# Re-laid-out weight tiles (matrix-major instead of slice-major) for raw, high and low parts, with a new matmul order in the down projection

A Trainium2 kernel in raw Bass, reviewed for correctness before it was run.

## The reference

~~~python
import numpy as np
import jax
import jax.numpy as jnp
def _softmax(x, axis=-1):
    return jax.nn.softmax(x, axis=axis)
def _gelu(x):
    return jax.nn.gelu(x, approximate=True)
def _silu(x):
    return jax.nn.silu(x)
def _sigmoid(x):
    return jax.nn.sigmoid(x)
def _layernorm(x, axis=-1, eps=1e-05):
    m = jnp.mean(x, axis=axis, keepdims=True)
    v = jnp.var(x, axis=axis, keepdims=True)
    return (x - m) / jnp.sqrt(v + eps)
def _scatter_add(tgt, idx, src, axis=0):
    return tgt.at[idx].add(src)
def _segment_sum(src, seg, n):
    return jax.ops.segment_sum(src, seg, n)
kernel_name = 'mk_cond_resid_d1_seqx_r8_4de8da'
def setup_inputs(seed: int=0):
    np.random.seed(seed)
    _w = jnp.asarray
    def _rec_inputs():
        import jax
        import jax.numpy as jnp
        _rk = jax.random.key(seed)
        x = -0.0005207 + 1.001 * jax.random.normal(jax.random.fold_in(_rk, 1), (8, 128, 128), jnp.float32)
        _lenS = 128 - jax.random.randint(jax.random.fold_in(_rk, 7), (8,), 0, max(1, 128 // 4) + 1, jnp.int32)
        _lenS2 = 128 - jax.random.randint(jax.random.fold_in(_rk, 8), (8,), 0, max(1, 128 // 4) + 1, jnp.int32)
        fside_Bx8_0 = jax.random.uniform(jax.random.fold_in(_rk, 11), (8, 8), jnp.float32, 0.0, 0.556406)
        condB_sharedgateprob = jax.random.uniform(jax.random.fold_in(_rk, 12), (8,), jnp.float32, 0.0, 0.794948)
        return (x, fside_Bx8_0, condB_sharedgateprob)
    x, fside_Bx8_0, condB_sharedgateprob = _rec_inputs()
    def _L0_cond_setup():
        import jax, jax.numpy as jnp
        import numpy as np
        E, B, S, D, F = (8, 2, 128, 128, 512)
        key = jax.random.key(seed)
        ks = jax.random.split(key, 9)
        sc_d = 1.0 / np.sqrt(D)
        sc_f = 1.0 / np.sqrt(F)
        hidden_states = jax.random.normal(ks[0], (B, S, D), dtype=jnp.float32)
        gating_probs = jax.nn.softmax(jax.random.normal(ks[1], (B, E), dtype=jnp.float32), axis=-1)
        shared_gate_prob = jax.nn.sigmoid(jax.random.normal(ks[2], (B, 1), dtype=jnp.float32))
        Wg = jax.random.normal(ks[3], (E, D, F), dtype=jnp.float32) * sc_d
        Wu = jax.random.normal(ks[4], (E, D, F), dtype=jnp.float32) * sc_d
        Wd = jax.random.normal(ks[5], (E, F, D), dtype=jnp.float32) * sc_f
        Sg = jax.random.normal(ks[6], (D, F), dtype=jnp.float32) * sc_d
        Su = jax.random.normal(ks[7], (D, F), dtype=jnp.float32) * sc_d
        Sd = jax.random.normal(ks[8], (F, D), dtype=jnp.float32) * sc_f
        return {'hidden_states': hidden_states, 'gating_probs': gating_probs, 'shared_gate_prob': shared_gate_prob, 'Wg': Wg, 'Wu': Wu, 'Wd': Wd, 'Sg': Sg, 'Su': Su, 'Sd': Sd}
    _L0_cond_all = _L0_cond_setup()
    _L0_cond_in = {k: v for k, v in _L0_cond_all.items() if k in ('Wg', 'Wu', 'Wd', 'Sg', 'Su', 'Sd')}
    del _L0_cond_all
    return {'x': x, 'fside_Bx8_0': fside_Bx8_0, 'condB_sharedgateprob': condB_sharedgateprob, 'L0_cond_Wg': _L0_cond_in['Wg'], 'L0_cond_Wu': _L0_cond_in['Wu'], 'L0_cond_Wd': _L0_cond_in['Wd'], 'L0_cond_Sg': _L0_cond_in['Sg'], 'L0_cond_Su': _L0_cond_in['Su'], 'L0_cond_Sd': _L0_cond_in['Sd']}
def reference(x, fside_Bx8_0, condB_sharedgateprob, L0_cond_Wg, L0_cond_Wu, L0_cond_Wd, L0_cond_Sg, L0_cond_Su, L0_cond_Sd):
    import jax
    import jax.numpy as jnp
    def _L0_cond_ref(hidden_states, gating_probs, shared_gate_prob, Wg, Wu, Wd, Sg, Su, Sd):
        import jax, jax.numpy as jnp
        import numpy as np
        E, B, S, D, F = (8, 2, 128, 128, 512)
        h = hidden_states
        g = jnp.einsum('bsd,edf->ebsf', h, Wg)
        u = jnp.einsum('bsd,edf->ebsf', h, Wu)
        expert_outs = jnp.einsum('ebsf,efd->ebsd', jax.nn.silu(g) * u, Wd)
        expert_output = jnp.einsum('be,ebsd->bsd', gating_probs, expert_outs)
        shared = jnp.einsum('bsf,fd->bsd', jax.nn.silu(h @ Sg) * (h @ Su), Sd)
        sg = shared_gate_prob[:, :, None]
        return (1.0 - sg) * expert_output + sg * shared
    x = x + _L0_cond_ref(x, fside_Bx8_0, condB_sharedgateprob[:, None], L0_cond_Wg, L0_cond_Wu, L0_cond_Wd, L0_cond_Sg, L0_cond_Su, L0_cond_Sd)
    return x
_drawn_inputs = setup_inputs
def setup_inputs(seed=0):
    import zlib
    import numpy as np
    out = dict(_drawn_inputs(seed))
    spreads = {}
    factors = {}
    for name, (base, spread) in spreads.items():
        noise = np.random.default_rng([zlib.crc32(name.encode()), seed]).standard_normal(out[name].shape)
        drawn = base * np.exp(spread * noise) if base else spread * noise
        out[name] = jnp.asarray(drawn.astype(out[name].dtype))
    for name, factor in factors.items():
        out[name] = (out[name] * factor).astype(out[name].dtype)
    return out
~~~

## The kernel before

This version passed the check below.

~~~python
from contextlib import ExitStack
import concourse.bass as bass
from concourse import mybir
FP32 = mybir.dt.float32
FP32R = mybir.dt.float32r
BF16 = mybir.dt.bfloat16
ALU = mybir.AluOpType
ACT = mybir.ActivationFunctionType
P = 128
HALVES = 2
LAG = 2
BANKS = 2
HB = 4
GATE, UP, DOWN = range(3)
DMA = 16
WARM_UP = 7
def build(nc, x, gates, shared_gate, Wg, Wu, Wd, Sg, Su, Sd, out):
    B, S, D = x.shape
    E, _, F = Wg.shape
    assert S == P and D == P and F % P == 0
    NF = F // P
    UNITS = NF * HALVES
    HBATCH = B // HALVES
    N = HBATCH * S
    PAIRS = E // 2
    LAST = (E + 1) * UNITS - 1
    PIECES = [(0, 0, HBATCH), (1, 0, HBATCH // 2), (1, HBATCH // 2, HBATCH // 2)]
    PREPARE = [("slice", 0), ("half", 0)] + [("slice", n) for n in range(1, NF)] + [("half", 1)]
    FIRST_LO = [(UP, 0, 1), (UP, 1, NF), (DOWN, 0, NF)]
    assert E % 2 == 0 and UNITS % HB == 0 and UNITS % BANKS == 0 and LAG == BANKS and UNITS == LAG + len(PREPARE)
    ctx = ExitStack()
    with ctx:
        def sbuf(name, shape, dtype):
            return ctx.enter_context(nc.sbuf_tensor(name, shape, dtype))
        def sem(name):
            return ctx.enter_context(nc.semaphore(name))
        x_nat = sbuf("x_nat", [P, B, D], FP32)
        x_t = sbuf("x_t", [P, HALVES, N], FP32)
        x_hi = sbuf("x_hi", [P, HALVES, N], FP32R)
        x_lo = sbuf("x_lo", [P, HALVES, N], FP32R)
        xs_nat = sbuf("xs_nat", [P, HBATCH, D], FP32)
        xs = sbuf("xs", [P, HALVES, N], FP32)
        xs_hi = [sbuf(f"xs_hi{i}", [P, HALVES, N], FP32R) for i in range(2)]
        xs_lo = [sbuf(f"xs_lo{i}", [P, HALVES, N], FP32R) for i in range(2)]
        w_raw = [sbuf(f"w_raw{i}", [P, NF, 3, P], FP32) for i in range(2)]
        w_hi = [sbuf(f"w_hi{i}", [P, NF, 3, P], FP32R) for i in range(2)]
        w_lo = [sbuf(f"w_lo{i}", [P, NF, 3, P], FP32R) for i in range(2)]
        silu = [sbuf(f"silu{i}", [P, N], FP32) for i in range(BANKS)]
        h_hi = [sbuf(f"h_hi{i}", [P, N], FP32R) for i in range(HB)]
        h_lo = [sbuf(f"h_lo{i}", [P, N], FP32R) for i in range(HB)]
        h_last = sbuf("h_last", [P, N], FP32)
        gates_sb = sbuf("gates_sb", [P, B, E], FP32)
        sg_sb = sbuf("sg_sb", [P, B], FP32)
        not_sg = sbuf("not_sg", [P, B], FP32)
        coef = sbuf("coef", [P, E + 1, B], FP32)
        ident = sbuf("ident", [P, P], FP32)
        zeros = sbuf("zeros", [P, N], BF16)
        table = sbuf("table", [P, 1], FP32)
        y_t = sbuf("y_t", [P, HALVES, N], FP32)
        out_sb = sbuf("out_sb", [P, B, D], FP32)
        def banks(name, n):
            return [ctx.enter_context(nc.psum_tensor(f"{name}{i}", [P, N], FP32)) for i in range(n)]
        y_ps = banks("y_ps", HALVES)
        g_ps = banks("g_ps", BANKS)
        u_ps = banks("u_ps", BANKS)
        h_ps = banks("h_ps", BANKS)
        back_ps = g_ps + u_ps[:1]
        x_loaded = [sem(f"x_loaded{h}") for h in range(HALVES)]
        sg_loaded = sem("sg_loaded")
        gates_loaded = sem("gates_loaded")
        first_w_loaded = [sem(f"first_w_loaded{k}") for k in range(3)]
        w_loaded = [sem(f"w_loaded{i}") for i in range(2)]
        zeros_set = sem("zeros_set")
        ident_zeroed = sem("ident_zeroed")
        ident_built = sem("ident_built")
        one_minus = sem("one_minus")
        coef_ready = sem("coef_ready")
        x_transposed = sem("x_transposed")
        xs_nat_done = sem("xs_nat_done")
        xs_transposed = sem("xs_transposed")
        x_hi_done = sem("x_hi_done")
        x_lo_done = sem("x_lo_done")
        x_t_done = sem("x_t_done")
        first_xs_done = sem("first_xs_done")
        first_xs_lo_done = sem("first_xs_lo_done")
        first_w_hi_done = sem("first_w_hi_done")
        first_gate_lo_done = sem("first_gate_lo_done")
        first_w_lo_done = sem("first_w_lo_done")
        xs_done = sem("xs_done")
        xs_hi_done = sem("xs_hi_done")
        xs_lo_done = sem("xs_lo_done")
        w_hi_done = sem("w_hi_done")
        w_lo_done = sem("w_lo_done")
        gate_done = sem("gate_done")
        up_done = sem("up_done")
        silu_done = sem("silu_done")
        hidden_done = sem("hidden_done")
        h_hi_done = sem("h_hi_done")
        h_lo_done = sem("h_lo_done")
        down_done = sem("down_done")
        y_copied = sem("y_copied")
        y_transposed = sem("y_transposed")
        out_ready = sem("out_ready")
        out_stored = sem("out_stored")
        x_view = x.rearrange("b s d -> s b d")
        out_view = out.rearrange("b s d -> s b d")
        def half(t, h):
            return t[:, h * HBATCH:(h + 1) * HBATCH, :]
        def in_slices(w):
            return w.rearrange("d (n j) -> d n j", j=P)
        def in_rows(w):
            return w.rearrange("(n p) d -> p n d", p=P)
        def f32(t):
            return t.bitcast(FP32)
        block = ctx.enter_context(nc.Block())
        @block.sync
        def _(sp):
            sp.dma_start(half(x_nat, 0), half(x_view, 0)).then_inc(x_loaded[0], DMA)
            sp.dma_start(w_raw[0][:, :, UP, :], in_slices(Su)).then_inc(first_w_loaded[UP], DMA)
            sp.dma_start(w_raw[0][:, :, DOWN, :], in_rows(Sd)).then_inc(first_w_loaded[DOWN], DMA)
            sp.dma_start(half(x_nat, 1), half(x_view, 1)).then_inc(x_loaded[1], DMA)
            def load_expert(r, buf):
                sp.dma_start(w_raw[buf][:, :, GATE, :], in_slices(Wg[r])).then_inc(w_loaded[buf], DMA)
                sp.dma_start(w_raw[buf][:, :, UP, :], in_slices(Wu[r])).then_inc(w_loaded[buf], DMA)
                sp.dma_start(w_raw[buf][:, :, DOWN, :], in_rows(Wd[r])).then_inc(w_loaded[buf], DMA)
            load_expert(0, 1)
            sp.wait_ge(first_w_hi_done, 3)
            sp.wait_ge(first_gate_lo_done, 1)
            sp.wait_ge(first_w_lo_done, len(FIRST_LO))
            load_expert(1, 0)
            with sp.Fori(0, PAIRS - 1) as i:
                sp.wait_ge(w_lo_done, 2 * NF * i + NF)
                load_expert(2 * i + 2, 1)
                sp.wait_ge(w_lo_done, 2 * NF * i + 2 * NF)
                load_expert(2 * i + 3, 0)
            for p, (h, a, n) in enumerate(PIECES):
                b = h * HBATCH + a
                sp.wait_ge(out_ready, p + 1)
                sp.dma_start(out_view[:, b:b + n, :], out_sb[:, b:b + n, :]).then_inc(out_stored, DMA)
            sp.wait_ge(out_stored, len(PIECES) * DMA)
        @block.gpsimd
        def _(pool):
            pool.dma_start(sg_sb[:, :], shared_gate.partition_broadcast(P)).then_inc(sg_loaded, DMA)
            pool.memset(ident[:, :], 0.0).then_inc(ident_zeroed, 1)
            pool.wait_ge(ident_zeroed, 1)
            pool.affine_select(out=ident[:, :], in_=ident[:, :], compare_op=ALU.not_equal, fill=1.0,
                               base=0, pattern=[[-1, P]], channel_multiplier=1).then_inc(ident_built, 1)
            pool.dma_start(gates_sb[:, :, :], gates.partition_broadcast(P)).then_inc(gates_loaded, DMA)
            for k, n, m in FIRST_LO:
                pool.wait_ge(first_w_hi_done, k + 1)
                pool.tensor_tensor(w_lo[0][:, n:m, k, :], w_raw[0][:, n:m, k, :],
                                   f32(w_hi[0][:, n:m, k, :]), ALU.subtract).then_inc(first_w_lo_done, 1)
            def tokens(h):
                pool.wait_ge(x_hi_done, h + 1)
                pool.wait_ge(x_lo_done, h + 1)
                pool.tensor_tensor(x_t[:, h, :], f32(x_hi[:, h, :]), f32(x_lo[:, h, :]), ALU.add)\
                    .then_inc(x_t_done, 1)
            def prepare(e, buf, halves_before, slices_before, second):
                for h in range(HALVES):
                    if not second:
                        tokens(h)
                        pool.wait_ge(x_t_done, h + 1)
                    pool.wait_ge(xs_hi_done, halves_before + h + 1)
                    if second:
                        pool.wait_ge(xs_lo_done, halves_before - HALVES + h + 1)
                    else:
                        pool.wait_ge(first_xs_lo_done, h + 1)
                    c = coef[:, e, h * HBATCH:(h + 1) * HBATCH]
                    pool.tensor_tensor(
                        xs[:, h, :].rearrange("p (b s) -> p b s", b=HBATCH),
                        x_t[:, h, :].rearrange("p (b s) -> p b s", b=HBATCH),
                        c.unsqueeze(2).to_broadcast([P, HBATCH, S]), ALU.mult).then_inc(xs_done, 1)
                def slice_lo(n):
                    pool.wait_ge(w_hi_done, slices_before + n + 1)
                    pool.tensor_tensor(w_lo[buf][:, n, :, :], w_raw[buf][:, n, :, :],
                                       f32(w_hi[buf][:, n, :, :]), ALU.subtract).then_inc(w_lo_done, 1)
                def half_lo(h):
                    pool.wait_ge(xs_hi_done, halves_before + HALVES + h + 1)
                    pool.tensor_tensor(xs_lo[buf][:, h, :], xs[:, h, :], f32(xs_hi[buf][:, h, :]),
                                       ALU.subtract).then_inc(xs_lo_done, 1)
                for kind, n in PREPARE:
                    (slice_lo if kind == "slice" else half_lo)(n)
            pool.wait_ge(coef_ready, 2)
            prepare(1, 1, 0, 0, second=False)
            with pool.Fori(0, PAIRS - 1) as i:
                for q in range(2):
                    prepare(2 * i + 2 + q, q, 2 * HALVES * i + HALVES * (q + 1),
                            2 * NF * i + NF * (q + 1), second=True)
            prepare(E, 0, HALVES * (E - 1), NF * (E - 1), second=True)
        @block.scalar
        def _(act):
            act.dma_start(w_raw[0][:, :, GATE, :], in_slices(Sg)).then_inc(first_w_loaded[GATE], DMA)
            act.wait_ge(zeros_set, 1)
            act.activation(table[:, :], zeros[:, 0:1], ACT.Silu)
            def first_hi(k):
                act.wait_ge(first_w_loaded[k], DMA)
                act.activation(w_hi[0][:, :, k, :], w_raw[0][:, :, k, :], ACT.Copy)\
                   .then_inc(first_w_hi_done, 1)
            def first_x_hi(h):
                act.wait_ge(x_transposed, h + 1)
                act.activation(x_hi[:, h, :], y_ps[h][:, :], ACT.Copy).then_inc(x_hi_done, 1)
            def first_xs_hi(h):
                act.wait_ge(first_xs_done if h else xs_transposed, 1)
                act.activation(xs_hi[0][:, h, :], xs[:, h, :] if h else h_ps[0][:, :], ACT.Copy)\
                   .then_inc(xs_hi_done, 1)
            first_hi(GATE)
            first_x_hi(0)
            first_xs_hi(0)
            first_hi(UP)
            first_hi(DOWN)
            def xs_hi_half(h, buf, halves_before):
                act.wait_ge(xs_done, halves_before + h + 1)
                act.activation(xs_hi[buf][:, h, :], xs[:, h, :], ACT.Copy).then_inc(xs_hi_done, 1)
            def w_hi_slice(n, buf, loads):
                act.wait_ge(w_loaded[buf], 3 * DMA * loads)
                act.activation(w_hi[buf][:, n, :, :], w_raw[buf][:, n, :, :], ACT.Copy)\
                   .then_inc(w_hi_done, 1)
            def silu_of(n, k, first=False):
                act.wait_ge(gate_done, n + 1)
                if not first:
                    act.wait_ge(hidden_done, n - BANKS + 1)
                act.activation(silu[k % BANKS][:, :], g_ps[k % BANKS][:, :], ACT.Silu)\
                   .then_inc(silu_done, 1)
            def hidden_hi(n, k, first=False):
                act.wait_ge(hidden_done, n + 1)
                if not first:
                    act.wait_ge(down_done, n - HB + 1)
                act.activation(h_hi[k % HB][:, :], h_ps[k % BANKS][:, :], ACT.Copy)\
                   .then_inc(h_hi_done, 1)
            def split_next(k, buf, halves_before, loads):
                kind, n = PREPARE[k - LAG]
                if kind == "slice":
                    w_hi_slice(n, buf, loads)
                else:
                    xs_hi_half(n, buf, halves_before)
            def routed_units(base, nxt):
                for k in range(UNITS):
                    silu_of(base + k, k)
                    if nxt is None and k == UNITS - 1:
                        sum_to_sbuf(0)
                    if nxt is not None and k == LAG:
                        act.wait_ge(down_done, base)
                    if nxt is not None and k >= LAG:
                        split_next(k, *nxt)
                    if nxt is not None or k < UNITS - 1:
                        hidden_hi(base + k, k)
            def sum_to_sbuf(p):
                h, a, n = PIECES[p]
                act.wait_ge(down_done, LAST + 1 - NF * (HALVES - 1 - h))
                act.activation(y_t[:, h, a * S:(a + n) * S], y_ps[h][:, a * S:(a + n) * S], ACT.Copy)\
                   .then_inc(y_copied, 1)
            for k in range(BANKS):
                silu_of(k, k, first=True)
            hidden_hi(0, 0, first=True)
            first_x_hi(1)
            hidden_hi(1, 1, first=True)
            for k in range(BANKS, UNITS):
                silu_of(k, k)
                if k == BANKS:
                    first_xs_hi(1)
                split_next(k, 1, 0, 1)
                hidden_hi(k, k, first=k < HB)
            with act.Fori(0, PAIRS - 1) as i:
                base = 2 * UNITS * i + UNITS
                routed_units(base, (0, 2 * HALVES * i + HALVES, i + 1))
                routed_units(base + UNITS, (1, 2 * HALVES * i + 2 * HALVES, i + 2))
            routed_units((E - 1) * UNITS, (0, (E - 1) * HALVES, PAIRS))
            routed_units(E * UNITS, None)
            for p in range(1, len(PIECES)):
                sum_to_sbuf(p)
        @block.vector
        def _(dve):
            dve.memset(zeros[:, :], 0.0).then_inc(zeros_set, 1)
            def batches(t):
                return t.rearrange("p (b s) -> p b s", b=HBATCH)
            def shared_coef(h):
                c = coef[:, 0, h * HBATCH:(h + 1) * HBATCH]
                return c.unsqueeze(2).to_broadcast([P, HBATCH, P])
            def first_x_lo(h):
                dve.wait_ge(x_hi_done, h + 1)
                dve.tensor_tensor(x_lo[:, h, :], y_ps[h][:, :], f32(x_hi[:, h, :]), ALU.subtract)\
                   .then_inc(x_lo_done, 1)
            dve.wait_ge(sg_loaded, DMA)
            dve.tensor_copy(coef[:, 0, :], sg_sb[:, :]).then_inc(coef_ready, 1)
            dve.tensor_scalar(not_sg[:, :], sg_sb[:, :], -1.0, 1.0, ALU.mult, ALU.add)\
               .then_inc(one_minus, 1)
            dve.wait_ge(coef_ready, 1)
            dve.wait_ge(x_loaded[0], DMA)
            dve.tensor_tensor(xs_nat[:, :, :], half(x_nat, 0), shared_coef(0), ALU.mult)\
               .then_inc(xs_nat_done, 1)
            dve.wait_ge(first_w_hi_done, GATE + 1)
            dve.tensor_tensor(w_lo[0][:, :, GATE, :], w_raw[0][:, :, GATE, :],
                              f32(w_hi[0][:, :, GATE, :]), ALU.subtract).then_inc(first_gate_lo_done, 1)
            first_x_lo(0)
            dve.wait_ge(xs_hi_done, 1)
            dve.tensor_tensor(xs_lo[0][:, 0, :], h_ps[0][:, :], f32(xs_hi[0][:, 0, :]), ALU.subtract)\
               .then_inc(first_xs_lo_done, 1)
            dve.wait_ge(gates_loaded, DMA)
            dve.wait_ge(one_minus, 1)
            dve.tensor_tensor(coef[:, 1:, :].rearrange("p e b -> p b e"), gates_sb[:, :, :],
                              not_sg[:, :].unsqueeze(2).to_broadcast([P, B, E]), ALU.mult)\
               .then_inc(coef_ready, 1)
            def hidden(n, k, first=False, to=None):
                dve.wait_ge(silu_done, n + 1)
                dve.wait_ge(up_done, n + 1)
                if not first:
                    dve.wait_ge(h_lo_done, n - BANKS + 1)
                dve.tensor_tensor((to or h_ps[k % BANKS])[:, :], silu[k % BANKS][:, :], u_ps[k % BANKS][:, :],
                                  ALU.mult).then_inc(hidden_done, 1)
            def hidden_lo(n, k):
                dve.wait_ge(h_hi_done, n + 1)
                dve.tensor_tensor(h_lo[k % HB][:, :], h_ps[k % BANKS][:, :], f32(h_hi[k % HB][:, :]),
                                  ALU.subtract).then_inc(h_lo_done, 1)
            hidden(0, 0, first=True)
            hidden(1, 1, first=True)
            hidden_lo(0, 0)
            first_x_lo(1)
            dve.tensor_tensor(batches(xs[:, 1, :]), batches(y_ps[1][:, :]), shared_coef(1),
                              ALU.mult).then_inc(first_xs_done, 1)
            for k in range(2, UNITS):
                hidden(k, k)
                hidden_lo(k - 1, k - 1)
                if k == 2:
                    dve.wait_ge(xs_hi_done, 2)
                    dve.wait_ge(first_xs_done, 1)
                    dve.tensor_tensor(xs_lo[0][:, 1, :], xs[:, 1, :], f32(xs_hi[0][:, 1, :]),
                                      ALU.subtract).then_inc(first_xs_lo_done, 1)
            with dve.Fori(1, E) as e:
                for k in range(UNITS):
                    hidden(UNITS * e + k, k)
                    hidden_lo(UNITS * e + k - 1, (k - 1) % UNITS)
            for k in range(UNITS - 1):
                hidden(UNITS * E + k, k)
                hidden_lo(UNITS * E + k - 1, (k - 1) % UNITS)
            hidden_lo(LAST - 1, UNITS - 2)
            hidden(LAST, UNITS - 1, to=h_last)
            for p, (h, a, n) in enumerate(PIECES):
                b = h * HBATCH + a
                dve.wait_ge(y_transposed, p + 1)
                dve.tensor_tensor(out_sb[:, b:b + n, :],
                                  back_ps[p][:, 0:n * D].rearrange("p (b d) -> p b d", b=n),
                                  x_nat[:, b:b + n, :], ALU.add).then_inc(out_ready, 1)
        @block.tensor
        def _(pe):
            pe.wait_ge(zeros_set, 1)
            for _ in range(WARM_UP):
                pe.matmul(g_ps[1][:, :], zeros[:, 0:P], zeros[:, :], start=True, stop=True)
            pe.wait_ge(ident_built, 1)
            def transpose(tokens, bank, first, done):
                for b in range(HBATCH):
                    last = pe.transpose(bank[:, b * S:(b + 1) * S], tokens[:, first + b, :],
                                        ident[:, :])
                last.then_inc(done, 1)
            def down(n, k, buf, begin=False):
                f, h = k % NF, k // NF
                hi, lo = w_hi[buf][:, f, DOWN, :], w_lo[buf][:, f, DOWN, :]
                pe.wait_ge(h_hi_done, n + 1)
                pe.matmul(y_ps[h][:, :], hi, h_hi[k % HB][:, :], start=begin, stop=False,
                          skip_group_check=True)
                pe.matmul(y_ps[h][:, :], lo, h_hi[k % HB][:, :], start=False, stop=False,
                          skip_group_check=True)
                pe.wait_ge(h_lo_done, n + 1)
                pe.matmul(y_ps[h][:, :], hi, h_lo[k % HB][:, :], start=False,
                          stop=f == NF - 1, skip_group_check=True)\
                  .then_inc(down_done, 1)
            def shared_gate_unit(k):
                f, h = k % NF, k // NF
                g = g_ps[k % BANKS]
                if k >= BANKS:
                    pe.wait_ge(silu_done, k - BANKS + 1)
                pe.wait_ge(first_w_hi_done, GATE + 1)
                pe.wait_ge(x_hi_done, h + 1)
                pe.matmul(g[:, :], w_hi[0][:, f, GATE, :], x_hi[:, h, :], start=True, stop=False)
                pe.wait_ge(first_gate_lo_done, 1)
                pe.matmul(g[:, :], w_lo[0][:, f, GATE, :], x_hi[:, h, :], start=False, stop=False)
                pe.wait_ge(x_lo_done, h + 1)
                pe.matmul(g[:, :], w_hi[0][:, f, GATE, :], x_lo[:, h, :], start=False, stop=True)\
                  .then_inc(gate_done, 1)
            def shared_up_unit(k):
                f, h = k % NF, k // NF
                u = u_ps[k % BANKS]
                if k >= BANKS:
                    pe.wait_ge(hidden_done, k - BANKS + 1)
                pe.wait_ge(first_w_hi_done, UP + 1)
                pe.wait_ge(xs_hi_done, h + 1)
                pe.matmul(u[:, :], w_hi[0][:, f, UP, :], xs_hi[0][:, h, :], start=True, stop=False)
                pe.wait_ge(first_xs_lo_done, h + 1)
                pe.matmul(u[:, :], w_hi[0][:, f, UP, :], xs_lo[0][:, h, :], start=False, stop=False)
                pe.wait_ge(first_w_lo_done, min(f, 1) + 1)
                pe.matmul(u[:, :], w_lo[0][:, f, UP, :], xs_hi[0][:, h, :], start=False, stop=True)\
                  .then_inc(up_done, 1)
            pe.wait_ge(x_loaded[0], DMA)
            transpose(x_nat, y_ps[0], 0, x_transposed)
            pe.wait_ge(xs_nat_done, 1)
            transpose(xs_nat, h_ps[0], 0, xs_transposed)
            for k in range(BANKS):
                shared_gate_unit(k)
            for k in range(BANKS):
                shared_up_unit(k)
            pe.wait_ge(x_loaded[1], DMA)
            transpose(x_nat, y_ps[1], HBATCH, x_transposed)
            for k in range(BANKS, UNITS):
                shared_gate_unit(k)
                shared_up_unit(k)
                if k == BANKS:
                    pe.wait_ge(first_w_hi_done, DOWN + 1)
                    pe.wait_ge(first_w_lo_done, len(FIRST_LO))
                down(k - LAG, k - LAG, 0, begin=(k - LAG) % NF == 0)
            def routed_expert(base, buf, halves_before, slices_before):
                for k in range(UNITS):
                    f, h = k % NF, k // NF
                    g, u = g_ps[k % BANKS], u_ps[k % BANKS]
                    if h == 0:
                        pe.wait_ge(w_lo_done, slices_before + f + 1)
                    if f == 0:
                        pe.wait_ge(xs_lo_done, halves_before + h + 1)
                    pe.wait_ge(silu_done, base + k - BANKS + 1)
                    hi, lo = w_hi[buf][:, f, GATE, :], w_lo[buf][:, f, GATE, :]
                    pe.matmul(g[:, :], hi, x_hi[:, h, :], start=True, stop=False)
                    pe.matmul(g[:, :], hi, x_lo[:, h, :], start=False, stop=False)
                    pe.matmul(g[:, :], lo, x_hi[:, h, :], start=False, stop=True).then_inc(gate_done, 1)
                    pe.wait_ge(hidden_done, base + k - BANKS + 1)
                    hi, lo = w_hi[buf][:, f, UP, :], w_lo[buf][:, f, UP, :]
                    pe.matmul(u[:, :], hi, xs_hi[buf][:, h, :], start=True, stop=False)
                    pe.matmul(u[:, :], hi, xs_lo[buf][:, h, :], start=False, stop=False)
                    pe.matmul(u[:, :], lo, xs_hi[buf][:, h, :], start=False, stop=True)\
                      .then_inc(up_done, 1)
                    down(base + k - LAG, (k - LAG) % UNITS, buf if k >= LAG else 1 - buf)
            with pe.Fori(0, PAIRS) as i:
                for q in range(2):
                    routed_expert(2 * UNITS * i + UNITS * (q + 1), 1 - q,
                                  2 * HALVES * i + HALVES * q, 2 * NF * i + NF * q)
            def transpose_back(p):
                h, a, n = PIECES[p]
                pe.wait_ge(y_copied, p + 1)
                for b in range(n):
                    last = pe.transpose(back_ps[p][:, b * D:(b + 1) * D],
                                        y_t[:, h, (a + b) * S:(a + b + 1) * S], ident[:, :])
                last.then_inc(y_transposed, 1)
            down(LAST - 1, UNITS - 2, 0)
            pe.wait_ge(hidden_done, LAST + 1)
            pe.matmul(y_ps[1][:, :], w_raw[0][:, NF - 1, DOWN, :], h_last[:, :], start=False, stop=True,
                      skip_group_check=True).then_inc(down_done, 1)
            for p in range(len(PIECES)):
                transpose_back(p)
_INS = ["x", "fside_Bx8_0", "condB_sharedgateprob", "L0_cond_Wg", "L0_cond_Wu", "L0_cond_Wd",
        "L0_cond_Sg", "L0_cond_Su", "L0_cond_Sd"]
def kernel(**inputs):
    import numpy as _np
    import concourse.bacc as _bacc
    from concourse import mybir as _mybir
    from concourse.bass_utils import run_bass_kernel_spmd as _run
    nc = _bacc.Bacc("TRN2", target_bir_lowering=False, num_devices=1)
    arrays, args = {}, []
    for name in _INS:
        a = _np.ascontiguousarray(inputs[name])
        arrays[f"in_{name}"] = a
        args.append(nc.dram_tensor(f"in_{name}", a.shape, _mybir.dt.from_np(a.dtype),
                                   kind="ExternalInput").ap())
    shape = arrays["in_x"].shape
    out = nc.dram_tensor("out", shape, _mybir.dt.float32, kind="ExternalOutput").ap()
    build(nc, *args, out)
    r = _run(nc, [arrays], core_ids=[0])
    return r.results[0]["out"]
~~~

## The change

The weight tiles `w_raw`, `w_hi` and `w_lo` become `[P, 3, NF, P]`, so each gate, up or down matrix occupies one contiguous 2 KiB run per partition. Each weight DMA then lands as a long run instead of four separate 512-byte pieces. In `down`, the low-part product is issued first, so the two products that use the high weights follow one another. The arithmetic, the three-term fp32r split and the semaphore protocol stay as they were.

~~~diff
--- before.py
+++ after.py
@@ -41,11 +41,11 @@
         xs_nat = sbuf("xs_nat", [P, HBATCH, D], FP32)
         xs = sbuf("xs", [P, HALVES, N], FP32)
         xs_hi = [sbuf(f"xs_hi{i}", [P, HALVES, N], FP32R) for i in range(2)]
         xs_lo = [sbuf(f"xs_lo{i}", [P, HALVES, N], FP32R) for i in range(2)]
-        w_raw = [sbuf(f"w_raw{i}", [P, NF, 3, P], FP32) for i in range(2)]
-        w_hi = [sbuf(f"w_hi{i}", [P, NF, 3, P], FP32R) for i in range(2)]
-        w_lo = [sbuf(f"w_lo{i}", [P, NF, 3, P], FP32R) for i in range(2)]
+        w_raw = [sbuf(f"w_raw{i}", [P, 3, NF, P], FP32) for i in range(2)]
+        w_hi = [sbuf(f"w_hi{i}", [P, 3, NF, P], FP32R) for i in range(2)]
+        w_lo = [sbuf(f"w_lo{i}", [P, 3, NF, P], FP32R) for i in range(2)]
         silu = [sbuf(f"silu{i}", [P, N], FP32) for i in range(BANKS)]
         h_hi = [sbuf(f"h_hi{i}", [P, N], FP32R) for i in range(HB)]
         h_lo = [sbuf(f"h_lo{i}", [P, N], FP32R) for i in range(HB)]
         h_last = sbuf("h_last", [P, N], FP32)
@@ -115,15 +115,15 @@
         block = ctx.enter_context(nc.Block())
         @block.sync
         def _(sp):
             sp.dma_start(half(x_nat, 0), half(x_view, 0)).then_inc(x_loaded[0], DMA)
-            sp.dma_start(w_raw[0][:, :, UP, :], in_slices(Su)).then_inc(first_w_loaded[UP], DMA)
-            sp.dma_start(w_raw[0][:, :, DOWN, :], in_rows(Sd)).then_inc(first_w_loaded[DOWN], DMA)
+            sp.dma_start(w_raw[0][:, UP, :, :], in_slices(Su)).then_inc(first_w_loaded[UP], DMA)
+            sp.dma_start(w_raw[0][:, DOWN, :, :], in_rows(Sd)).then_inc(first_w_loaded[DOWN], DMA)
             sp.dma_start(half(x_nat, 1), half(x_view, 1)).then_inc(x_loaded[1], DMA)
             def load_expert(r, buf):
-                sp.dma_start(w_raw[buf][:, :, GATE, :], in_slices(Wg[r])).then_inc(w_loaded[buf], DMA)
-                sp.dma_start(w_raw[buf][:, :, UP, :], in_slices(Wu[r])).then_inc(w_loaded[buf], DMA)
-                sp.dma_start(w_raw[buf][:, :, DOWN, :], in_rows(Wd[r])).then_inc(w_loaded[buf], DMA)
+                sp.dma_start(w_raw[buf][:, GATE, :, :], in_slices(Wg[r])).then_inc(w_loaded[buf], DMA)
+                sp.dma_start(w_raw[buf][:, UP, :, :], in_slices(Wu[r])).then_inc(w_loaded[buf], DMA)
+                sp.dma_start(w_raw[buf][:, DOWN, :, :], in_rows(Wd[r])).then_inc(w_loaded[buf], DMA)
             load_expert(0, 1)
             sp.wait_ge(first_w_hi_done, 3)
             sp.wait_ge(first_gate_lo_done, 1)
             sp.wait_ge(first_w_lo_done, len(FIRST_LO))
@@ -147,10 +147,10 @@
                                base=0, pattern=[[-1, P]], channel_multiplier=1).then_inc(ident_built, 1)
             pool.dma_start(gates_sb[:, :, :], gates.partition_broadcast(P)).then_inc(gates_loaded, DMA)
             for k, n, m in FIRST_LO:
                 pool.wait_ge(first_w_hi_done, k + 1)
-                pool.tensor_tensor(w_lo[0][:, n:m, k, :], w_raw[0][:, n:m, k, :],
-                                   f32(w_hi[0][:, n:m, k, :]), ALU.subtract).then_inc(first_w_lo_done, 1)
+                pool.tensor_tensor(w_lo[0][:, k, n:m, :], w_raw[0][:, k, n:m, :],
+                                   f32(w_hi[0][:, k, n:m, :]), ALU.subtract).then_inc(first_w_lo_done, 1)
             def tokens(h):
                 pool.wait_ge(x_hi_done, h + 1)
                 pool.wait_ge(x_lo_done, h + 1)
                 pool.tensor_tensor(x_t[:, h, :], f32(x_hi[:, h, :]), f32(x_lo[:, h, :]), ALU.add)\
@@ -171,10 +171,10 @@
                         x_t[:, h, :].rearrange("p (b s) -> p b s", b=HBATCH),
                         c.unsqueeze(2).to_broadcast([P, HBATCH, S]), ALU.mult).then_inc(xs_done, 1)
                 def slice_lo(n):
                     pool.wait_ge(w_hi_done, slices_before + n + 1)
-                    pool.tensor_tensor(w_lo[buf][:, n, :, :], w_raw[buf][:, n, :, :],
-                                       f32(w_hi[buf][:, n, :, :]), ALU.subtract).then_inc(w_lo_done, 1)
+                    pool.tensor_tensor(w_lo[buf][:, :, n, :], w_raw[buf][:, :, n, :],
+                                       f32(w_hi[buf][:, :, n, :]), ALU.subtract).then_inc(w_lo_done, 1)
                 def half_lo(h):
                     pool.wait_ge(xs_hi_done, halves_before + HALVES + h + 1)
                     pool.tensor_tensor(xs_lo[buf][:, h, :], xs[:, h, :], f32(xs_hi[buf][:, h, :]),
                                        ALU.subtract).then_inc(xs_lo_done, 1)
@@ -188,14 +188,14 @@
                             2 * NF * i + NF * (q + 1), second=True)
             prepare(E, 0, HALVES * (E - 1), NF * (E - 1), second=True)
         @block.scalar
         def _(act):
-            act.dma_start(w_raw[0][:, :, GATE, :], in_slices(Sg)).then_inc(first_w_loaded[GATE], DMA)
+            act.dma_start(w_raw[0][:, GATE, :, :], in_slices(Sg)).then_inc(first_w_loaded[GATE], DMA)
             act.wait_ge(zeros_set, 1)
             act.activation(table[:, :], zeros[:, 0:1], ACT.Silu)
             def first_hi(k):
                 act.wait_ge(first_w_loaded[k], DMA)
-                act.activation(w_hi[0][:, :, k, :], w_raw[0][:, :, k, :], ACT.Copy)\
+                act.activation(w_hi[0][:, k, :, :], w_raw[0][:, k, :, :], ACT.Copy)\
                    .then_inc(first_w_hi_done, 1)
             def first_x_hi(h):
                 act.wait_ge(x_transposed, h + 1)
                 act.activation(x_hi[:, h, :], y_ps[h][:, :], ACT.Copy).then_inc(x_hi_done, 1)
@@ -212,9 +212,9 @@
                 act.wait_ge(xs_done, halves_before + h + 1)
                 act.activation(xs_hi[buf][:, h, :], xs[:, h, :], ACT.Copy).then_inc(xs_hi_done, 1)
             def w_hi_slice(n, buf, loads):
                 act.wait_ge(w_loaded[buf], 3 * DMA * loads)
-                act.activation(w_hi[buf][:, n, :, :], w_raw[buf][:, n, :, :], ACT.Copy)\
+                act.activation(w_hi[buf][:, :, n, :], w_raw[buf][:, :, n, :], ACT.Copy)\
                    .then_inc(w_hi_done, 1)
             def silu_of(n, k, first=False):
                 act.wait_ge(gate_done, n + 1)
                 if not first:
@@ -288,10 +288,10 @@
             dve.wait_ge(x_loaded[0], DMA)
             dve.tensor_tensor(xs_nat[:, :, :], half(x_nat, 0), shared_coef(0), ALU.mult)\
                .then_inc(xs_nat_done, 1)
             dve.wait_ge(first_w_hi_done, GATE + 1)
-            dve.tensor_tensor(w_lo[0][:, :, GATE, :], w_raw[0][:, :, GATE, :],
-                              f32(w_hi[0][:, :, GATE, :]), ALU.subtract).then_inc(first_gate_lo_done, 1)
+            dve.tensor_tensor(w_lo[0][:, GATE, :, :], w_raw[0][:, GATE, :, :],
+                              f32(w_hi[0][:, GATE, :, :]), ALU.subtract).then_inc(first_gate_lo_done, 1)
             first_x_lo(0)
             dve.wait_ge(xs_hi_done, 1)
             dve.tensor_tensor(xs_lo[0][:, 0, :], h_ps[0][:, :], f32(xs_hi[0][:, 0, :]), ALU.subtract)\
                .then_inc(first_xs_lo_done, 1)
@@ -352,13 +352,13 @@
                                         ident[:, :])
                 last.then_inc(done, 1)
             def down(n, k, buf, begin=False):
                 f, h = k % NF, k // NF
-                hi, lo = w_hi[buf][:, f, DOWN, :], w_lo[buf][:, f, DOWN, :]
+                hi, lo = w_hi[buf][:, DOWN, f, :], w_lo[buf][:, DOWN, f, :]
                 pe.wait_ge(h_hi_done, n + 1)
-                pe.matmul(y_ps[h][:, :], hi, h_hi[k % HB][:, :], start=begin, stop=False,
+                pe.matmul(y_ps[h][:, :], lo, h_hi[k % HB][:, :], start=begin, stop=False,
                           skip_group_check=True)
-                pe.matmul(y_ps[h][:, :], lo, h_hi[k % HB][:, :], start=False, stop=False,
+                pe.matmul(y_ps[h][:, :], hi, h_hi[k % HB][:, :], start=False, stop=False,
                           skip_group_check=True)
                 pe.wait_ge(h_lo_done, n + 1)
                 pe.matmul(y_ps[h][:, :], hi, h_lo[k % HB][:, :], start=False,
                           stop=f == NF - 1, skip_group_check=True)\
@@ -369,26 +369,26 @@
                 if k >= BANKS:
                     pe.wait_ge(silu_done, k - BANKS + 1)
                 pe.wait_ge(first_w_hi_done, GATE + 1)
                 pe.wait_ge(x_hi_done, h + 1)
-                pe.matmul(g[:, :], w_hi[0][:, f, GATE, :], x_hi[:, h, :], start=True, stop=False)
+                pe.matmul(g[:, :], w_hi[0][:, GATE, f, :], x_hi[:, h, :], start=True, stop=False)
                 pe.wait_ge(first_gate_lo_done, 1)
-                pe.matmul(g[:, :], w_lo[0][:, f, GATE, :], x_hi[:, h, :], start=False, stop=False)
+                pe.matmul(g[:, :], w_lo[0][:, GATE, f, :], x_hi[:, h, :], start=False, stop=False)
                 pe.wait_ge(x_lo_done, h + 1)
-                pe.matmul(g[:, :], w_hi[0][:, f, GATE, :], x_lo[:, h, :], start=False, stop=True)\
+                pe.matmul(g[:, :], w_hi[0][:, GATE, f, :], x_lo[:, h, :], start=False, stop=True)\
                   .then_inc(gate_done, 1)
             def shared_up_unit(k):
                 f, h = k % NF, k // NF
                 u = u_ps[k % BANKS]
                 if k >= BANKS:
                     pe.wait_ge(hidden_done, k - BANKS + 1)
                 pe.wait_ge(first_w_hi_done, UP + 1)
                 pe.wait_ge(xs_hi_done, h + 1)
-                pe.matmul(u[:, :], w_hi[0][:, f, UP, :], xs_hi[0][:, h, :], start=True, stop=False)
+                pe.matmul(u[:, :], w_hi[0][:, UP, f, :], xs_hi[0][:, h, :], start=True, stop=False)
                 pe.wait_ge(first_xs_lo_done, h + 1)
-                pe.matmul(u[:, :], w_hi[0][:, f, UP, :], xs_lo[0][:, h, :], start=False, stop=False)
+                pe.matmul(u[:, :], w_hi[0][:, UP, f, :], xs_lo[0][:, h, :], start=False, stop=False)
                 pe.wait_ge(first_w_lo_done, min(f, 1) + 1)
-                pe.matmul(u[:, :], w_lo[0][:, f, UP, :], xs_hi[0][:, h, :], start=False, stop=True)\
+                pe.matmul(u[:, :], w_lo[0][:, UP, f, :], xs_hi[0][:, h, :], start=False, stop=True)\
                   .then_inc(up_done, 1)
             pe.wait_ge(x_loaded[0], DMA)
             transpose(x_nat, y_ps[0], 0, x_transposed)
             pe.wait_ge(xs_nat_done, 1)
@@ -414,14 +414,14 @@
                         pe.wait_ge(w_lo_done, slices_before + f + 1)
                     if f == 0:
                         pe.wait_ge(xs_lo_done, halves_before + h + 1)
                     pe.wait_ge(silu_done, base + k - BANKS + 1)
-                    hi, lo = w_hi[buf][:, f, GATE, :], w_lo[buf][:, f, GATE, :]
+                    hi, lo = w_hi[buf][:, GATE, f, :], w_lo[buf][:, GATE, f, :]
                     pe.matmul(g[:, :], hi, x_hi[:, h, :], start=True, stop=False)
                     pe.matmul(g[:, :], hi, x_lo[:, h, :], start=False, stop=False)
                     pe.matmul(g[:, :], lo, x_hi[:, h, :], start=False, stop=True).then_inc(gate_done, 1)
                     pe.wait_ge(hidden_done, base + k - BANKS + 1)
-                    hi, lo = w_hi[buf][:, f, UP, :], w_lo[buf][:, f, UP, :]
+                    hi, lo = w_hi[buf][:, UP, f, :], w_lo[buf][:, UP, f, :]
                     pe.matmul(u[:, :], hi, xs_hi[buf][:, h, :], start=True, stop=False)
                     pe.matmul(u[:, :], hi, xs_lo[buf][:, h, :], start=False, stop=False)
                     pe.matmul(u[:, :], lo, xs_hi[buf][:, h, :], start=False, stop=True)\
                       .then_inc(up_done, 1)
@@ -438,9 +438,9 @@
                                         y_t[:, h, (a + b) * S:(a + b + 1) * S], ident[:, :])
                 last.then_inc(y_transposed, 1)
             down(LAST - 1, UNITS - 2, 0)
             pe.wait_ge(hidden_done, LAST + 1)
-            pe.matmul(y_ps[1][:, :], w_raw[0][:, NF - 1, DOWN, :], h_last[:, :], start=False, stop=True,
+            pe.matmul(y_ps[1][:, :], w_raw[0][:, DOWN, NF - 1, :], h_last[:, :], start=False, stop=True,
                       skip_group_check=True).then_inc(down_done, 1)
             for p in range(len(PIECES)):
                 transpose_back(p)
 _INS = ["x", "fside_Bx8_0", "condB_sharedgateprob", "L0_cond_Wg", "L0_cond_Wu", "L0_cond_Wd",
~~~

## The check

The check is the build for the chip, then a run in the instruction-level simulator with its race detector on. The run must end, and the outputs must be finite and agree with the reference within bounds. The ways it can end:

A. it passes
B. a data race: two accesses to the same memory (SBUF, PSUM or DRAM) that nothing orders, a PSUM bank conflict among them
C. a semaphore race: a wait that different increments can meet, or an increment or clear that is not ordered with a wait and can change what the wait sees
D. deadlock or hang: instructions wait on each other for ever, whether the build finds the cycle, the simulator stops, or the run times out
E. NaN or inf turns up in an output or on the way
F. wrong values: finite, but they differ from the reference by more than the check allows
G. a read of memory that was never written or still holds another tile's data, or an access out of bounds
H. the build refuses the kernel: no space, an operand or instruction that the hardware rules do not allow, or a check of the builder such as low-precision accumulation
I. the chip stops the program with an error

## The review, before the run

**Completeness of the index swap.** A missed site would be the worst fault: `[:, f, GATE, :]` on the new shape would mix matrices, and f = 3 would run out of bounds. The uses by engine are:
- sync: `Su`, `Sd` and the three DMAs of `load_expert`.
- gpsimd: the `FIRST_LO` loop and `slice_lo`.
- scalar: the `Sg` DMA, `first_hi` and `w_hi_slice`.
- vector: the first gate low part.
- tensor: `down`, three operands in `shared_gate_unit`, three in `shared_up_unit`, both pairs in `routed_expert`, and the last `w_raw[0][:, DOWN, NF - 1, :]`.

All are converted, with the matrix index before the slice index. `k, n:m` in `FIRST_LO` is in the right order.

**Shapes and operand rules.** DMA destinations are `[P, 4, 128]`, matching `in_slices` and `in_rows`. For `Sd`/`Wd`, a contiguous destination meets a strided source; the `x_nat` load already has that form. The slice operations are `[P, 3, 128]` with step 512 and a unit inner step. The old `first_hi` and DVE gate subtract already used strided two-level patterns. Stationary operands remain 128 contiguous columns. The `f32` bitcast keeps the element size. Bytes per partition are unchanged, so space is unaffected.

**Races on weight tiles.** Each access names the same logical elements as before, so only detector precision could matter. Slice accesses now interleave: ACT writes `[:, :, n, :]` while Pool and PE use other slices. The earlier version already had interleaved concurrent accesses, such as three DMAs into `[:, :, k, :]` of one tile, and it passed.

**Reuse of `w_hi` and `w_lo`.** ACT runs `act.wait_ge(down_done, base)` at `k == LAG` before the first split into the old buffer. `down_done` is still on the third matmul of `down`, after both other reads. Pool writes `w_lo` only after `w_hi_done`, so it inherits that order.

**Reuse of `w_raw`.** Sync waits for `w_lo_done` 2·NF·i+NF, then +2·NF. These are four whole slices each, which cover all three matrices in either layout. Expert index 7 loads into buffer 0 at i = 2 and nothing overwrites it, so the final fp32 matmul reads the right down weights.

**The reordered `down`.** The low product now comes first, so `w_lo` must be ready sooner.
- Shared expert: before `down(0)` at k = 2, PE waits `first_w_hi_done` 3 and `first_w_lo_done` 3.
- Routed experts: slice f's `w_lo_done` wait is at k = f, while its first `down` is at k = f+2.
- For k < LAG, `1 - buf` holds the previous expert, whose four slices PE already waited for. ACT cannot overwrite it before `down_done` reaches `base`.

No new wait is introduced, so no new cycle can form.

**PSUM accumulation.** `start=begin` moved with the first position and now sits on the low product. The high product follows with `start=False`, so it adds. Leaving the flag on the high product in second place would have erased the low term, because the Trainium skill's PSUM page says a starting matmul overwrites its outputs. `begin` is true at units 0 and 4, once per half. The earlier readers of `y_ps[0]` are closed by `x_lo_done`; those of `y_ps[1]` are closed by `x_lo_done` and `xs_hi_done` 2, both waited in units 4 before `down(4)`.

**h buffers.** `h_hi` is read by the first two matmuls and `h_lo` by the third, as before. Release by `down_done` n−HB+1 still covers them.

**Semaphore counts.** There are four `w_hi_done` and four `w_lo_done` per expert, three loads of 16 per buffer fill, and one `down_done` per unit. No increment was added or removed.

**Numerics.** Only the fp32 summation order of two terms changes.

The place deserving least trust is the first matmul of `down`, where the start flag and low-part readiness meet; both are closed above.

Chances: A 94%, B 2%, C 0.5%, D 0.5%, E 0.3%, F 1.2%, G 0.5%, H 0.8%, I 0.2%.

Forecast: A

## The result

The version passed the check.

## Which parts matter

Each of these was run through the same check:

- the change without its part at lines 45 to 125 (from `w_raw = [sbuf(f"w_raw{i}", [P, NF, 3, P], FP32) for i in range(2)]`) of the kernel before: was refused by the build ("IndexError: slice (Some(1), Some(4), None) for dimension 2 is out of range [0, 3] for [128, 4, 3, 128] /   line 462, in kernel: build(nc, *args, out) /   line 141, in build: @block.gpsimd")
- the change without its part at lines 292 to 360 (from `dve.tensor_tensor(w_lo[0][:, :, GATE, :], w_raw[0][:, :, GATE, :],`) of the kernel before: was refused by the build ("IndexError: index 3 for dimension 1 is out of range [0, 3) for [128, 3, 4, 128]. Note bass does not support negative indexing. /   line 462, in kernel: build(nc, *args, out) /   line 343, in build: @block.tensor")
- the change without its part at lines 373 to 390 (from `pe.matmul(g[:, :], w_hi[0][:, f, GATE, :], x_hi[:, h, :], start=True, `) of the kernel before: was refused by the build ("IndexError: index 3 for dimension 1 is out of range [0, 3) for [128, 3, 4, 128]. Note bass does not support negative indexing. /   line 462, in kernel: build(nc, *args, out) /   line 343, in build: @block.tensor")

## Why

**Every site was converted.** The shape went from `[P, NF, 3, P]` to `[P, 3, NF, P]`, and every access that names a matrix or a slice had to swap its two middle indices. The three runs with a part left out show what happens when one side stays behind.

- Old declarations and sync loads kept: the build refused a slice `(Some(1), Some(4), None)` on dimension 2 of `[128, 4, 3, 128]`, in the gpsimd block. That matches the second `FIRST_LO` entry, `(UP, 1, NF)`, in `w_lo[0][:, k, n:m, :]`. The first entry, with 0:1, is in range.
- Old vector subtract and old `down` kept: index 3 on dimension 1 of `[128, 3, 4, 128]` was refused, in the tensor block. `down` first meets f = 3 when it is called for unit 3.
- Old `shared_gate_unit` and `shared_up_unit` kept: the same refusal. `shared_gate_unit(3)` is the first access with f = 3.

**The refusals depend on the sizes.** They come because NF is 4 and there are 3 matrices, so the bounds check catches only index 3 or a slice that ends at 4. With f = 1, a stale `w_hi[0][:, f, GATE, :]` is in range and names slice 0 of the up matrix. A stale `w_lo[0][:, :, GATE, :]` is also in range and would take slice 0 of all three matrices. The second run fits this: it held that stale vector subtract, yet the reported error came from the tensor block, which stands later in the code. A stale vector subtract alone was not run.

**The start flag in `down`.** The first matmul is now `pe.matmul(y_ps[h][:, :], lo, h_hi[k % HB][:, :], start=begin, stop=False,` and the high product follows with `start=False`. Had the flag stayed with `hi` in second place, that matmul would have overwritten the low term of units 0 and 4. `begin` is true only there, once for each half. That slip was not run.

**Low weights are needed one matmul earlier.** No wait had to move, because readiness was already established outside `down`.

- Shared expert: `pe.wait_ge(first_w_lo_done, len(FIRST_LO))` stands before `down` of unit 0, and the count 3 covers all three Pool subtracts.
- Routed experts: `pe.wait_ge(w_lo_done, slices_before + f + 1)` is met at unit f, two units before `down` reads that slice.
- For k below `LAG`, `down` takes the previous expert's buffer, all of whose slices PE has waited for.

**Reuse of the weight buffers.** `act.wait_ge(down_done, base)` at `k == LAG` precedes the first split into the old buffer. The increment remains on the third matmul of `down`, so it follows both reordered ones. Pool's `slice_lo` writes a low slice only after `pool.wait_ge(w_hi_done, slices_before + n + 1)`. Had the increment been on an earlier matmul, `down_done` alone would no longer have covered the later ones (not run).

**Raw weights.** Sync reloads after `w_lo_done` reaches 2·NF·i + NF and then 2·NF·i + 2·NF. Each group of four increments covers four slices of all three matrices, in either layout. The last matmul reads `w_raw[0][:, DOWN, NF - 1, :]`, which no later load overwrites.

**Not settled.** The new matmul order was never run without the new layout, so its own effect is not isolated. Nothing shows whether either change is faster.

## On a chip

The pass leaves open how the rounding of the copies into `FP32R` tiles and the fp32r products on a chip compare with the simulator's; nothing shown settles that. It also says nothing of speed: the code makes each weight destination 2 KiB contiguous per partition where it was four 512-byte pieces, but `in_rows` still reads its source in 512-byte rows, and no timing is shown.

## The review in hindsight

The forecast was right. Two steps decided it. One was the site-by-site list of index swaps, with the remark that "f = 3 would run out of bounds", which two of the runs with a part left out confirm by their index 3 refusals. The other was the work on `down`: "`start=begin` moved with the first position", together with the waits on `first_w_lo_done` and `w_lo_done` that already stood before the earlier use of `lo`.

One real gap: the review named mixed matrices and out-of-bounds access together as the cost of a missed site, but did not sort the sites by which the build would refuse. The whole-matrix form `[:, :, GATE, :]` is in range under both shapes, so those sites needed the closest reading where both operands could be stale alike (the vector subtract and `first_hi`); a stale load would have set a `[P, 3, 128]` destination against a `[P, 4, 128]` source.

## What to carry to other kernels

When a tile's axes are exchanged, list every access by engine and compare it with the new shape, loads and one-off tail instructions included. A bounds check at build catches a stale index only where it falls outside the dimension it now addresses; indices valid in both orders pass it. When matmuls of an accumulation group are reordered, check that the start flag stays with the first one issued, that the operand now read first is already waited for, and that the releasing increment stays on the last.
